# A change to a kernel

A Trainium2 kernel in raw Bass. Each change is traced through the code before it is run; then its result is given, and at the end why.

## The inputs

From the reference program:

~~~python
kernel_name = 'mk_conv_preact_d1_conv_nhwc256_868303'
_drawn_inputs = setup_inputs
def setup_inputs(seed: int = 0):
    np.random.seed(seed)
    _w = jnp.asarray
    def _rec_inputs():
        import jax
        import jax.numpy as jnp
        _gk = jax.random.key(seed)
        x = 7.22e-05 + 1 * jax.random.normal(jax.random.fold_in(_gk, 1), (32, 32, 32, 256), jnp.float32)
        return x
    x = _rec_inputs()
    def _L0_conv_setup():
        import jax, jax.numpy as jnp
        import numpy as np
        C = 256
        key = jax.random.key(seed)
        ks = jax.random.split(key, 9)
        B, H, W = (32, 32, 32)
        s = C ** (-0.5)
        inputs = jax.random.normal(ks[0], (B, H, W, C), jnp.float32)
        Wq = jax.random.normal(ks[1], (C, C), jnp.float32) * s
        Wk = jax.random.normal(ks[2], (C, C), jnp.float32) * s
        Wv = jax.random.normal(ks[3], (C, C), jnp.float32) * s
        Wo = jax.random.normal(ks[4], (C, C), jnp.float32) * s
        bq = jnp.zeros((C,), jnp.float32)
        bk = jnp.zeros((C,), jnp.float32)
        bv = jnp.zeros((C,), jnp.float32)
        bo = jnp.zeros((C,), jnp.float32)
        return {'inputs': inputs, 'Wq': Wq, 'bq': bq, 'Wk': Wk, 'bk': bk, 'Wv': Wv, 'bv': bv, 'Wo': Wo, 'bo': bo}
    _L0_conv_all = _L0_conv_setup()
    _L0_conv_in = {k: v for k, v in _L0_conv_all.items() if k in ('Wq', 'bq', 'Wk', 'bk', 'Wv', 'bv', 'Wo', 'bo', )}
    del _L0_conv_all
    return {
        "x": x,
        "L0_conv_Wq": _L0_conv_in["Wq"],
        "L0_conv_bq": _L0_conv_in["bq"],
        "L0_conv_Wk": _L0_conv_in["Wk"],
        "L0_conv_bk": _L0_conv_in["bk"],
        "L0_conv_Wv": _L0_conv_in["Wv"],
        "L0_conv_bv": _L0_conv_in["bv"],
        "L0_conv_Wo": _L0_conv_in["Wo"],
        "L0_conv_bo": _L0_conv_in["bo"],
    }
def setup_inputs(seed=0):
    import zlib
    import numpy as np
    out = dict(_drawn_inputs(seed))
    spreads = {'L0_conv_bq': (0.0, 0.8),
     'L0_conv_bk': (0.0, 0.8),
     'L0_conv_bv': (0.0, 0.1),
     'L0_conv_bo': (0.0, 0.1)}
    factors = {}
    for name, (base, spread) in spreads.items():
        noise = np.random.default_rng([zlib.crc32(name.encode()), seed]).standard_normal(out[name].shape)
        drawn = base * np.exp(spread * noise) if base else spread * noise
        out[name] = jnp.asarray(drawn.astype(out[name].dtype))
    for name, factor in factors.items():
        out[name] = (out[name] * factor).astype(out[name].dtype)
    return out
~~~

## The kernel

This version passes the check below.

~~~python
from contextlib import ExitStack
import concourse.bass as bass
from concourse import mybir
F32 = mybir.dt.float32
F32R = mybir.dt.float32r
ALU = mybir.AluOpType
ACT = mybir.ActivationFunctionType
AX_X = mybir.AxisListType.X
P = 128
GROUPS = 32
EPS = 1e-5
def attention_kernel(nc, x, x_turned, wq, bq, wk, bk, wv, bv, wo, bo, out):
    B, H, W, C = x.shape
    N = H * W
    T = N // P
    K = C // P
    CH = 2
    Q = N // CH
    TQ = Q // P
    GC = C // GROUPS
    PIECE = 2
    NP = T // PIECE
    SQ = 32
    NQ = P // SQ
    NG = SQ // GC
    QB = Q // SQ
    SB = 4
    VC = C + 2
    SCALE = float(C) ** -0.5
    x_v = x.rearrange("b h w c -> b (h w) c").rearrange("b (p t) c -> b p t c", t=T)
    out_v = out.rearrange("b h w c -> b (h w) c").rearrange("b (p t) c -> b p t c", t=T)
    with ExitStack() as ctx:
        def sb(name, shape, dt=F32):
            return ctx.enter_context(nc.sbuf_tensor(name, shape, dt))
        def sem(name):
            return ctx.enter_context(nc.semaphore(name))
        def banks(name, n):
            return [ctx.enter_context(nc.psum_tensor(f"{name}{i}", [P, 512], F32)) for i in range(n)]
        ps_s = banks("ps_s", SB)
        ps_o = banks("ps_o", TQ)
        ps_g = [ps_o[0], ps_o[1], ps_s[2], ps_s[3]]
        ps_turn = [ps_o[0], ps_o[1], ps_s[2]]
        ps_a, ps_vo, ps_gb, ps_ob = ps_s[0], ps_s[1], ps_s[3], ps_o[3]
        ident = sb("ident", [P, P])
        ones = sb("ones", [P, P])
        minus_half = sb("minus_half", [P, NG])
        a_hi = sb("a_hi", [P, K, C], F32R)
        a_lo = sb("a_lo", [P, K, C], F32R)
        vo_hi = sb("vo_hi", [P, K, C], F32R)
        vo_lo = sb("vo_lo", [P, K, C], F32R)
        g_bias = sb("g_bias", [P, K])
        out_bias = sb("out_bias", [P, C])
        x_t = sb("x_t", [P, K, N])
        h_hi = sb("h_hi", [P, K, N], F32R)
        h_lo = sb("h_lo", [P, K, N], F32R)
        g_hi = sb("g_hi", [P, K, N], F32R)
        g_lo = sb("g_lo", [P, K, N], F32R)
        v_hi = sb("v_hi", [P, T, VC], F32R)
        v_lo = sb("v_lo", [P, T, C], F32R)
        bn_parts = sb("bn_parts", [P, K, 2, 6])
        chan = sb("chan", [P, 2, SQ])
        chan_turned = sb("chan_turned", [P, 2, SQ])
        mean_sum = sb("mean_sum", [P, NG])
        dev = sb("dev", [P, NG, GC])
        dev2 = sb("dev2", [P, NG, GC])
        spread = sb("spread", [P, NG, GC])
        var_sum = sb("var_sum", [P, NG])
        g_var = sb("g_var", [P, NG])
        group_stats = sb("group_stats", [P, 2, NG])
        norm = sb("norm", [P, 2, SQ])
        s_buf = [sb(f"s_buf{c}", [P, T, Q]) for c in range(CH)]
        p_hi = [sb(f"p_hi{c}", [P, T, Q], F32R) for c in range(CH)]
        p_lo = [sb(f"p_lo{c}", [P, T, Q], F32R) for c in range(CH)]
        top2 = sb("top2", [P, 2, Q])
        top_turned = sb("top_turned", [P, Q])
        part_max = sb("part_max", [P, QB])
        parts = sb("parts", [SQ, NQ, QB])
        query_max = sb("query_max", [P, QB])
        row_max = sb("row_max", [P, Q])
        rden = sb("rden", [P, T])
        o_buf = [sb(f"o_buf{c}", [P, TQ, C]) for c in range(CH)]
        raw = s_buf[1][:, 0:4, :].rearrange("p w (k n) -> p w k n", k=K)
        turned = s_buf[1][:, 4:7, :].rearrange("p w (k n) -> p w k n", k=K)
        tail = s_buf[1][:, 7, :]
        bq_col, bv_col = tail[:, 0:K], tail[:, K:2 * K]
        bo_row = tail[0:1, 8:8 + C]
        bv_wide = o_buf[1][:, 0, 0:K * P].rearrange("p (k n) -> p k n", k=K)
        wqk_in = sem("wqk_in")
        wvo_in = sem("wvo_in")
        const_step = sem("const_step")
        w_turned_ps = sem("w_turned_ps")
        w_turned = sem("w_turned")
        bv_ready = sem("bv_ready")
        fold_ps = sem("fold_ps")
        fold_hi = sem("fold_hi")
        fold_done = sem("fold_done")
        x_copied = [sem(f"x_copied{c}") for c in range(CH)]
        xt_landed = [sem(f"xt_landed{k}") for k in range(K)]
        bn_done = sem("bn_done")
        chan_done = sem("chan_done")
        chan_turned_done = sem("chan_turned_done")
        mean_step = sem("mean_step")
        spread_step = sem("spread_step")
        var_done = sem("var_done")
        rstd_done = sem("rstd_done")
        norm_done = sem("norm_done")
        h_done = sem("h_done")
        h_hi_done = sem("h_hi_done")
        h_lo_done = sem("h_lo_done")
        g_ps = sem("g_ps")
        g_hi_done = sem("g_hi_done")
        g_lo_done = sem("g_lo_done")
        v_ps = sem("v_ps")
        v_hi_done = sem("v_hi_done")
        v_lo_done = sem("v_lo_done")
        s_ps = sem("s_ps")
        s_out = sem("s_out")
        top_step = sem("top_step")
        top_turned_done = sem("top_turned_done")
        part_max_done = sem("part_max_done")
        parts_gathered = sem("parts_gathered")
        query_max_done = sem("query_max_done")
        row_max_done = sem("row_max_done")
        diff_done = sem("diff_done")
        p_hi_done = sem("p_hi_done")
        p_done = sem("p_done")
        p_lo_done = sem("p_lo_done")
        o_ps = sem("o_ps")
        rden_done = sem("rden_done")
        o_out = sem("o_out")
        stored = [sem(f"stored{c}") for c in range(CH)]
        block = ctx.enter_context(nc.Block())
        def after(eng, semaphore, value):
            if not isinstance(value, int) or value > 0:
                eng.wait_ge(semaphore, value)
        def nothing(*_):
            pass
        def images(eng, body):
            body(0, True, False)
            with eng.Fori(1, B - 1) as b:
                body(b, False, False)
            body(B - 1, False, True)
        @block.sync
        def _(sp):
            def load_turned(b):
                after(sp, h_lo_done, b * 2)
                for k in range(K):
                    sp.dma_start(x_t[:, k, :], x_turned[b, k * P:(k + 1) * P, :]).then_inc(xt_landed[k], 16)
            def residual(b, c):
                after(sp, x_copied[c], b * 16)
                sp.dma_start(out_v[b, :, c * TQ:(c + 1) * TQ, :],
                             x_v[b, :, c * TQ:(c + 1) * TQ, :]).then_inc(x_copied[c], 16)
            def load_weight(n, w, landed):
                sp.dma_start(raw[:, n, :, :], w.rearrange("(k p) n -> p k n", p=P)).then_inc(landed, 16)
            load_weight(0, wq, wqk_in)
            load_weight(1, wk, wqk_in)
            with nc.allow_non_contiguous_dma(reason="a short vector, once"):
                sp.dma_start(bq_col, bq.rearrange("(k p) -> p k", p=P)).then_inc(wqk_in, 16)
            load_turned(0)
            load_weight(2, wv, wvo_in)
            load_weight(3, wo, wvo_in)
            with nc.allow_non_contiguous_dma(reason="a short vector, once"):
                sp.dma_start(bv_col, bv.rearrange("(k p) -> p k", p=P)).then_inc(wvo_in, 16)
            sp.dma_start(bo_row, bo.rearrange("(a n) -> a n", a=1)).then_inc(wvo_in, 16)
            residual(0, 0)
            residual(0, 1)
            def body(b, first, last):
                if not last:
                    load_turned(b + 1)
                    residual(b + 1, 0)
                    residual(b + 1, 1)
            images(sp, body)
            after(sp, x_copied[0], 16 * B)
            after(sp, x_copied[1], 16 * B)
            after(sp, stored[0], 16 * B)
            after(sp, stored[1], 16 * B)
        @block.gpsimd
        def _(pool):
            pool.memset(ident[:], 0.0).then_inc(const_step, 1)
            pool.memset(chan[:], 0.0).then_inc(const_step, 1)
            pool.memset(ones[:], 1.0).then_inc(const_step, 1)
            pool.memset(minus_half[:], -0.5).then_inc(const_step, 1)
            pool.memset(v_hi[:, :, C:C + 1].bitcast(F32), 1.0).then_inc(const_step, 1)
            pool.memset(v_hi[:, :, C + 1:VC].bitcast(F32), 0.0).then_inc(const_step, 1)
            pool.wait_ge(const_step, 6)
            pool.affine_select(out=ident[:], in_=ident[:], compare_op=ALU.not_equal, fill=1.0, base=0,
                               pattern=[[-1, P]], channel_multiplier=1).then_inc(const_step, 1)
            def store(b, c):
                after(pool, x_copied[c], b * 16 + 16)
                after(pool, o_out, b * 8 + (4 * c + 4))
                pool.dma_start(out_v[b, :, c * TQ:(c + 1) * TQ, :], o_buf[c][:],
                               accum_op=ALU.add).then_inc(stored[c], 16)
            def inverse_std(b):
                pool.wait_ge(var_done, b + 1)
                pool.tensor_tensor(group_stats[:, 1, :], g_var[:], minus_half[:], ALU.pow).then_inc(rstd_done, 1)
            inverse_std(0)
            def body(b, first, last):
                if not first:
                    store(b - 1, 1)
                if not last:
                    inverse_std(b + 1)
                store(b, 0)
            images(pool, body)
            store(B - 1, 1)
        @block.scalar
        def _(act):
            def h_parts(b):
                after(act, s_ps, b * 16)
                for k in range(K):
                    act.wait_ge(h_done, b * 2 + (k + 1))
                    nc.scalar.activation(h_hi[:, k, :], x_t[:, k, :], ACT.Copy).then_inc(h_hi_done, 1)
            def g_part(b, i):
                act.wait_ge(g_ps, b * 4 + (i + 1))
                c, k = i // 2, i % 2
                nc.scalar.activation(g_hi[:, k, c * Q:(c + 1) * Q], ps_g[i][:], ACT.Identity,
                                     bias=g_bias[:, k:k + 1]).then_inc(g_hi_done, 1)
            def v_part(b, i):
                act.wait_ge(v_ps, b * 4 + (i + 1))
                nc.scalar.activation(v_hi[:, 2 * i:2 * i + 2, 0:C], ps_g[i][:].rearrange("p (t n) -> p t n", t=2),
                                     ACT.Copy).then_inc(v_hi_done, 1)
            def scores_out(b, c, m):
                after(act, p_lo_done, b * 8 + (4 * c + m // PIECE + 1 - 8))
                act.wait_ge(s_ps, b * 16 + (8 * c + m + 1))
                nc.scalar.activation(s_buf[c][:, m, :], ps_s[(8 * c + m) % SB][:], ACT.Copy).then_inc(s_out, 1)
            def exponentials_hi(b, c, i):
                rows = slice(i * PIECE, (i + 1) * PIECE)
                if i == 0:
                    after(act, o_ps, b * 8 + (4 * c + 4 - 8))
                act.wait_ge(diff_done, b * 8 + (4 * c + i + 1))
                nc.scalar.activation(p_hi[c][:, rows, :], s_buf[c][:, rows, :], ACT.Exp,
                                     scale=SCALE).then_inc(p_hi_done, 1)
            def exponentials(b, c, i):
                piece = s_buf[c][:, i * PIECE:(i + 1) * PIECE, :]
                nc.scalar.activation(piece, piece, ACT.Exp, scale=SCALE).then_inc(p_done, 1)
            act.wait_ge(fold_ps, 1)
            nc.scalar.activation(a_hi[:], ps_a[:].rearrange("p (k n) -> p k n", k=K), ACT.Copy).then_inc(fold_hi, 1)
            h_parts(0)
            act.wait_ge(fold_ps, 3)
            nc.scalar.activation(vo_hi[:], ps_vo[:].rearrange("p (k n) -> p k n", k=K), ACT.Copy).then_inc(fold_hi, 1)
            act.wait_ge(fold_done, 2)
            for i in range(4):
                g_part(0, i)
            def softmax_beside(b, c, project):
                for i in range(NP - 1):
                    exponentials_hi(b, c, i)
                    if i == 1:
                        project(2)
                    exponentials(b, c, i)
                    if i == 0:
                        project(0)
                        project(1)
                    elif i == 1:
                        project(3)
            def last_exponentials(b, c):
                exponentials_hi(b, c, NP - 1)
                exponentials(b, c, NP - 1)
            def body(b, first, last):
                scores_out(b, 0, 0)
                if not first:
                    last_exponentials(b - 1, 1)
                for m in range(1, T):
                    scores_out(b, 0, m)
                if first:
                    for i in range(4):
                        v_part(b, i)
                softmax_beside(b, 0, nothing if first else (lambda i: v_part(b, i)))
                scores_out(b, 1, 0)
                last_exponentials(b, 0)
                for m in range(1, T):
                    scores_out(b, 1, m)
                if not last:
                    h_parts(b + 1)
                softmax_beside(b, 1, nothing if last else (lambda i: g_part(b + 1, i)))
            images(act, body)
            last_exponentials(B - 1, 1)
        @block.vector
        def _(dve):
            def channel_stats(b):
                for i in range(4):
                    h, k = i // 2, i % 2
                    if h == 0:
                        dve.wait_ge(xt_landed[k], b * 16 + 16)
                    nc.vector.bn_stats(bn_parts[:, k, h, :], x_t[:, k, h * Q:(h + 1) * Q]).then_inc(bn_done, 1)
            def channel_sums(b):
                for k in range(K):
                    nc.vector.bn_aggr(chan[:, :, k], bn_parts[:, k, :, :]).then_inc(chan_done, 1)
            def by_group(buf):
                return buf[:].unsqueeze(2).broadcast_to([P, NG, GC])
            def group_means(b):
                dve.wait_ge(chan_done, b * 2 + 2)
                nc.vector.transpose(chan_turned[:].rearrange("p s c -> p (s c)"),
                                    chan[:].rearrange("p s c -> p (s c)")).then_inc(chan_turned_done, 1)
                dve.wait_ge(chan_turned_done, b + 1)
                nc.vector.tensor_reduce(mean_sum[:], chan_turned[:, 0, :].rearrange("p (g c) -> p g c", c=GC), AX_X,
                                        ALU.add).then_inc(mean_step, 1)
            def group_spread(b):
                dve.wait_ge(mean_step, b * 2 + 1)
                nc.vector.scalar_tensor_tensor(out=dev[:], in0=by_group(mean_sum), scalar=-1.0 / GC,
                                               in1=chan_turned[:, 0, :].rearrange("p (g c) -> p g c", c=GC),
                                               op0=ALU.mult, op1=ALU.add).then_inc(spread_step, 1)
                nc.vector.tensor_scalar(group_stats[:, 0, :], mean_sum[:], 1.0 / GC, None,
                                        ALU.mult).then_inc(mean_step, 1)
                dve.wait_ge(spread_step, b * 4 + 1)
                nc.vector.tensor_tensor(dev2[:], dev[:], dev[:], ALU.mult).then_inc(spread_step, 1)
                dve.wait_ge(spread_step, b * 4 + 2)
                nc.vector.tensor_tensor(spread[:], chan_turned[:, 1, :].rearrange("p (g c) -> p g c", c=GC), dev2[:],
                                        ALU.add).then_inc(spread_step, 1)
            def group_variance(b):
                dve.wait_ge(spread_step, b * 4 + 3)
                nc.vector.tensor_reduce(var_sum[:], spread[:], AX_X, ALU.add).then_inc(spread_step, 1)
                dve.wait_ge(spread_step, b * 4 + 4)
                nc.vector.tensor_scalar(g_var[:], var_sum[:], 1.0 / GC, EPS, ALU.mult, ALU.add).then_inc(var_done, 1)
            def turn_back(b):
                dve.wait_ge(mean_step, b * 2 + 2)
                dve.wait_ge(rstd_done, b + 1)
                nc.vector.transpose(norm[:].rearrange("p s (g c) -> p (s g) c", c=GC),
                                    group_stats[:].rearrange("p s g -> p (s g)").unsqueeze(2)
                                    .broadcast_to([P, 2 * NG, GC])).then_inc(norm_done, 1)
            def normalise(b):
                dve.wait_ge(norm_done, b + 1)
                for k in range(K):
                    nc.vector.tensor_scalar(x_t[:, k, :], x_t[:, k, :], norm[:, 0, k:k + 1], norm[:, 1, k:k + 1],
                                            ALU.subtract, ALU.mult).then_inc(h_done, 1)
            def h_rest(b, k):
                dve.wait_ge(h_hi_done, b * 2 + (k + 1))
                nc.vector.tensor_tensor(h_lo[:, k, :], x_t[:, k, :], h_hi[:, k, :].bitcast(F32),
                                        ALU.subtract).then_inc(h_lo_done, 1)
            def g_rest(b, i):
                c, k = i // 2, i % 2
                cols = slice(c * Q, (c + 1) * Q)
                dve.wait_ge(g_hi_done, b * 4 + (i + 1))
                nc.vector.scalar_tensor_tensor(out=g_lo[:, k, cols], in0=ps_g[i][:], scalar=g_bias[:, k:k + 1],
                                               in1=g_hi[:, k, cols].bitcast(F32), op0=ALU.add,
                                               op1=ALU.subtract).then_inc(g_lo_done, 1)
            def v_rest(b, i):
                dve.wait_ge(v_hi_done, b * 4 + (i + 1))
                nc.vector.tensor_tensor(v_lo[:, 2 * i:2 * i + 2, :], ps_g[i][:].rearrange("p (t n) -> p t n", t=2),
                                        v_hi[:, 2 * i:2 * i + 2, 0:C].bitcast(F32), ALU.subtract).then_inc(v_lo_done, 1)
            def maxima(b, c, step):
                s, top = s_buf[c], top2[:, 0, :]
                left, right, to, tiles = ((s[:, 0:2, :], s[:, 2:4, :], top2[:], 4),
                                          (top2[:], s[:, 4:6, :], top2[:], 6),
                                          (top, top2[:, 1, :], top, 6),
                                          (top, s[:, 6, :], top, 7),
                                          (top, s[:, 7, :], top, 8))[step]
                if step:
                    dve.wait_ge(top_step, b * 10 + (5 * c + step))
                dve.wait_ge(s_out, b * 16 + (8 * c + tiles))
                nc.vector.tensor_tensor(to, left, right, ALU.max).then_inc(top_step, 1)
            def part_maxima(b, c):
                dve.wait_ge(top_step, b * 10 + (5 * c + 5))
                nc.vector.transpose(top_turned[:], top2[:, 0, :]).then_inc(top_turned_done, 1)
                dve.wait_ge(top_turned_done, b * 2 + (c + 1))
                nc.vector.tensor_reduce(part_max[:], top_turned[:].rearrange("p (i k) -> p i k", k=SQ), AX_X,
                                        ALU.max).then_inc(part_max_done, 1)
            def query_maxima(b, c):
                dve.wait_ge(part_max_done, b * 2 + (c + 1))
                for a in range(NQ):
                    nc.vector.tensor_copy(parts[:, a, :], part_max[a * SQ:(a + 1) * SQ, :]).then_inc(parts_gathered, 1)
                dve.wait_ge(parts_gathered, (b * 2 + (c + 1)) * NQ)
                for a in range(NQ):
                    nc.vector.tensor_reduce(query_max[a * SQ:(a + 1) * SQ, :], parts[:].rearrange("p a i -> p i a"),
                                            AX_X, ALU.max).then_inc(query_max_done, 1)
            def row_maxima(b, c):
                dve.wait_ge(query_max_done, (b * 2 + (c + 1)) * NQ)
                nc.vector.transpose(row_max[:].rearrange("p (i k) -> p i k", k=SQ),
                                    query_max[:].unsqueeze(2).broadcast_to([P, QB, SQ])).then_inc(row_max_done, 1)
            def difference(b, c, i):
                piece = s_buf[c][:, i * PIECE:(i + 1) * PIECE, :]
                if i == 0:
                    dve.wait_ge(row_max_done, b * 2 + (c + 1))
                nc.vector.tensor_tensor(piece, piece, row_max[:].unsqueeze(1).broadcast_to([P, PIECE, Q]),
                                        ALU.subtract).then_inc(diff_done, 1)
            def p_rest(b, c, i):
                rows = slice(i * PIECE, (i + 1) * PIECE)
                if i == 0:
                    after(dve, o_ps, b * 8 + (4 * c + 4 - 8))
                dve.wait_ge(p_done, b * 8 + (4 * c + i + 1))
                nc.vector.tensor_tensor(p_lo[c][:, rows, :], s_buf[c][:, rows, :], p_hi[c][:, rows, :].bitcast(F32),
                                        ALU.subtract).then_inc(p_lo_done, 1)
            def finish(b, c, j):
                t = c * TQ + j
                dve.wait_ge(o_ps, b * 8 + (4 * c + j + 1))
                nc.vector.reciprocal(rden[:, t:t + 1], ps_o[j][:, C:C + 1]).then_inc(rden_done, 1)
                if j == 0:
                    dve.wait_ge(fold_done, 4)
                    after(dve, stored[c], b * 16)
                dve.wait_ge(rden_done, b * 8 + (4 * c + j + 1))
                nc.vector.scalar_tensor_tensor(out=o_buf[c][:, j, :], in0=ps_o[j][:, 0:C], scalar=rden[:, t:t + 1],
                                               in1=out_bias[:], op0=ALU.mult, op1=ALU.add).then_inc(o_out, 1)
            def turned_out(n):
                dve.wait_ge(w_turned_ps, n + 1)
                nc.vector.tensor_copy(turned[:, n, :, :],
                                      ps_turn[n][:].rearrange("p (k n) -> p k n", k=K)).then_inc(w_turned, 1)
            def fold_rest(n, hi, lo, ps):
                dve.wait_ge(fold_hi, n + 1)
                nc.vector.tensor_tensor(lo[:], ps[:].rearrange("p (k n) -> p k n", k=K),
                                        hi[:].bitcast(F32), ALU.subtract).then_inc(fold_done, 1)
            turned_out(0)
            turned_out(1)
            channel_stats(0)
            dve.wait_ge(const_step, 7)
            dve.wait_ge(bn_done, 4)
            channel_sums(0)
            fold_rest(0, a_hi, a_lo, ps_a)
            dve.wait_ge(fold_ps, 2)
            nc.vector.tensor_copy(g_bias[:], ps_gb[:, 0:K]).then_inc(fold_done, 1)
            group_means(0)
            group_spread(0)
            group_variance(0)
            turned_out(2)
            dve.wait_ge(wvo_in, 16 * 4)
            dve.wait_ge(const_step, 7)
            for j in range(K):
                nc.vector.tensor_scalar(bv_wide[:, j, :], ones[:], bv_col[:, j:j + 1], None, ALU.mult).then_inc(bv_ready, 1)
            turn_back(0)
            normalise(0)
            for k in range(K):
                h_rest(0, k)
            fold_rest(1, vo_hi, vo_lo, ps_vo)
            dve.wait_ge(fold_ps, 4)
            nc.vector.tensor_copy(out_bias[:], ps_ob[:, 0:C]).then_inc(fold_done, 1)
            for i in range(4):
                g_rest(0, i)
            def softmax_beside(b, c, finish_tile, h_next, project, next_stats, next_sums):
                part_maxima(b, c)
                finish_tile(0)
                query_maxima(b, c)
                finish_tile(1)
                row_maxima(b, c)
                h_next(0)
                h_next(1)
                difference(b, c, 0)
                difference(b, c, 1)
                finish_tile(2)
                difference(b, c, 2)
                next_stats()
                project(0)
                next_sums()
                finish_tile(3)
                project(1)
                p_rest(b, c, 0)
                project(2)
                difference(b, c, 3)
                project(3)
                p_rest(b, c, 1)
                p_rest(b, c, 2)
                p_rest(b, c, 3)
            def body(b, first, last):
                def next_stats():
                    channel_stats(b + 1)
                    dve.wait_ge(bn_done, b * 4 + 8)
                for step in range(5):
                    maxima(b, 0, step)
                if first:
                    next_stats()
                    for i in range(4):
                        v_rest(b, i)
                    channel_sums(b + 1)
                    softmax_beside(b, 0, nothing, nothing, nothing, nothing, nothing)
                elif last:
                    softmax_beside(b, 0, lambda j: finish(b - 1, 1, j), nothing, lambda i: v_rest(b, i),
                                   nothing, nothing)
                else:
                    softmax_beside(b, 0, lambda j: finish(b - 1, 1, j), nothing, lambda i: v_rest(b, i),
                                   next_stats, lambda: channel_sums(b + 1))
                if not last:
                    group_means(b + 1)
                    group_spread(b + 1)
                maxima(b, 1, 0)
                if not last:
                    group_variance(b + 1)
                maxima(b, 1, 1)
                if not last:
                    turn_back(b + 1)
                maxima(b, 1, 2)
                if not last:
                    normalise(b + 1)
                maxima(b, 1, 3)
                maxima(b, 1, 4)
                softmax_beside(b, 1, lambda j: finish(b, 0, j), nothing if last else (lambda k: h_rest(b + 1, k)),
                               nothing if last else (lambda i: g_rest(b + 1, i)), nothing, nothing)
            images(dve, body)
            for j in range(TQ):
                finish(B - 1, 1, j)
        @block.tensor
        def _(pe):
            def product(ps, pairs, sem_done, start=True, stop=True):
                for n, (stationary, moving) in enumerate(pairs):
                    last = nc.tensor.matmul(ps, stationary, moving, start=start and n == 0,
                                            stop=stop and n == len(pairs) - 1)
                if sem_done is not None:
                    last.then_inc(sem_done, 1)
            wq_t, wk_t, wv_t = (turned[:, n, :, :] for n in range(3))
            wo_sb = raw[:, 3, :, :]
            def turn_weight(n):
                for j in range(K):
                    for k in range(K):
                        last = nc.tensor.transpose(ps_turn[n][:, j * C + k * P:j * C + (k + 1) * P],
                                                   raw[:, n, k, j * P:(j + 1) * P], ident[:])
                last.then_inc(w_turned_ps, 1)
            def fold(ps, left_t, right):
                for k in range(K):
                    product(ps[:, k * C:(k + 1) * C],
                            [(left_t[:, j, k * P:(k + 1) * P], right[:, j, :]) for j in range(K)],
                            fold_ps if k == K - 1 else None)
            def project_g(b):
                pe.wait_ge(h_hi_done, b * 2 + 2)
                pe.wait_ge(h_lo_done, b * 2 + 2)
                for i in range(4):
                    c, k = i // 2, i % 2
                    if i < 2:
                        after(pe, o_out, b * 8 + (i + 1 - 8))
                    elif i == 2:
                        after(pe, s_out, b * 16)
                    rows, cols = slice(k * P, (k + 1) * P), slice(c * Q, (c + 1) * Q)
                    product(ps_g[i][:], [(a[:, kk, rows], h[:, kk, cols]) for kk in range(K)
                                             for a, h in ((a_hi, h_hi), (a_hi, h_lo), (a_lo, h_hi))], g_ps)
            def project_v(b):
                for i in range(4):
                    if i < 2:
                        after(pe, o_out, b * 8 + (i + 1 - 4))
                    elif i == 2:
                        pe.wait_ge(s_out, b * 16 + 8)
                    for tt in range(2):
                        cols = slice((2 * i + tt) * P, (2 * i + tt + 1) * P)
                        product(ps_g[i][:, tt * C:(tt + 1) * C],
                                [(h[:, kk, cols], w[:, kk, :]) for kk in range(K)
                                 for h, w in ((h_hi, vo_hi), (h_hi, vo_lo), (h_lo, vo_hi))],
                                v_ps if tt == 1 else None)
            def scores(b, c, m):
                if m == 0:
                    pe.wait_ge(g_lo_done, b * 4 + (2 * c + 2))
                if m in (2, 3):
                    pe.wait_ge(v_lo_done if c else g_lo_done, b * 4 + (m + 1))
                after(pe, s_out, b * 16 + (8 * c + m + 1 - SB))
                rows, cols = slice(m * P, (m + 1) * P), slice(c * Q, (c + 1) * Q)
                product(ps_s[(8 * c + m) % SB][:], [(h[:, kk, rows], g[:, kk, cols]) for kk in range(K)
                                                    for h, g in ((h_hi, g_hi), (h_hi, g_lo), (h_lo, g_hi))], s_ps)
            def attend(b, c, j):
                if j == 0:
                    pe.wait_ge(v_lo_done, b * 4 + 4)
                if j >= 2:
                    after(pe, o_out, b * 8 + (4 * c + j + 1 - 4))
                ps, cols = ps_o[j], slice(j * P, (j + 1) * P)
                for m in range(T):
                    if j == 0 and m % PIECE == 0:
                        pe.wait_ge(p_lo_done, b * 8 + (4 * c + m // PIECE + 1))
                    nc.tensor.matmul(ps[:, 0:VC], p_hi[c][:, m, cols], v_hi[:, m, :], start=m == 0, stop=False)
                    nc.tensor.matmul(ps[:, 0:C], p_hi[c][:, m, cols], v_lo[:, m, :], start=False, stop=False)
                    last = nc.tensor.matmul(ps[:, 0:VC], p_lo[c][:, m, cols], v_hi[:, m, :], start=False,
                                            stop=m == T - 1)
                last.then_inc(o_ps, 1)
            pe.wait_ge(wqk_in, 16 * 3)
            pe.wait_ge(const_step, 7)
            turn_weight(0)
            turn_weight(1)
            pe.wait_ge(w_turned, 2)
            fold(ps_a, wq_t, wk_t)
            for k in range(K):
                product(ps_gb[:, k:k + 1], [(wk_t[:, j, k * P:(k + 1) * P], bq_col[:, j:j + 1]) for j in range(K)],
                        fold_ps if k == K - 1 else None)
            pe.wait_ge(wvo_in, 16 * 4)
            turn_weight(2)
            pe.wait_ge(w_turned, 3)
            fold(ps_vo, wv_t, wo_sb)
            pe.wait_ge(bv_ready, K)
            product(ps_ob[:, 0:C], [(bv_wide[:, j, :], wo_sb[:, j, :]) for j in range(K)]
                    + [(ones[0:1, :], bo_row)], fold_ps)
            pe.wait_ge(fold_done, 2)
            project_g(0)
            pe.wait_ge(fold_done, 4)
            def body(b, first, last):
                for m in range(T):
                    scores(b, 0, m)
                if not first:
                    for j in range(TQ):
                        attend(b - 1, 1, j)
                project_v(b)
                for m in range(T):
                    scores(b, 1, m)
                for j in range(TQ):
                    attend(b, 0, j)
                if not last:
                    project_g(b + 1)
            images(pe, body)
            for j in range(TQ):
                attend(B - 1, 1, j)
_INS = ['x'] + [f'L0_conv_{n}' for n in ('Wq', 'bq', 'Wk', 'bk', 'Wv', 'bv', 'Wo', 'bo')]
_OUTS = [((32, 32, 32, 256), 'float32')]
def kernel(**inputs):
    import numpy as _np
    import concourse.bacc as _bacc
    from concourse import mybir as _mybir
    from concourse.bass_utils import run_bass_kernel_spmd as _run
    nc = _bacc.Bacc("TRN2", target_bir_lowering=False, num_devices=1)
    arrays, args = {}, []
    for name in _INS:
        a = _np.ascontiguousarray(inputs[name])
        arrays[f"in_{name}_dram"] = a
        args.append(nc.dram_tensor(f"in_{name}_dram", a.shape, _mybir.dt.from_np(a.dtype), kind="ExternalInput").ap())
    for i, (shape, dtype) in enumerate(_OUTS):
        dt = _mybir.dt.from_np(_np.dtype(dtype))
        args.append(nc.dram_tensor(f"out_{i}_dram", shape, dt, kind="ExternalOutput").ap())
    B, H, W, C = arrays["in_x_dram"].shape
    x_turned = arrays["in_x_dram"].reshape(B, P, H * W // P, C).transpose(0, 3, 2, 1).reshape(B, C, H * W)
    arrays["in_x_turned_dram"] = _np.ascontiguousarray(x_turned)
    turned = nc.dram_tensor("in_x_turned_dram", x_turned.shape, _mybir.dt.float32, kind="ExternalInput").ap()
    attention_kernel(nc, args[0], turned, *args[1:])
    r = _run(nc, [arrays], core_ids=[0])
    got = tuple(r.results[0][f"out_{i}_dram"] for i in range(len(_OUTS)))
    return got[0]
~~~

## The check

Each version is built for the chip and then run in the instruction-level simulator with its race detector on. The run must end, and the outputs must be finite and agree with the reference within bounds. A version can fail by a data race, a semaphore race, a deadlock, NaN or inf, wrong values, a read of memory that it has not written, or a refusal by the build. The simulator fills memory that was never written with NaN and refuses most reads of bytes that still belong to an earlier tile.

## Change 1, to the kernel above

~~~diff
--- before.py
+++ after.py
@@ -135,11 +135,14 @@
                 eng.wait_ge(semaphore, value)
         def nothing(*_):
             pass
-        def images(eng, body):
+        def images(eng, body, last_image=None):
             body(0, True, False)
             with eng.Fori(1, B - 1) as b:
                 body(b, False, False)
-            body(B - 1, False, True)
+            if last_image is None:
+                body(B - 1, False, True)
+            else:
+                last_image(B - 1)
         @block.sync
         def _(sp):
             def load_turned(b):
@@ -173,7 +176,7 @@
             after(sp, x_copied[0], 16 * B)
             after(sp, x_copied[1], 16 * B)
             after(sp, stored[0], 16 * B)
-            after(sp, stored[1], 16 * B)
+            after(sp, stored[1], 16 * (B - 1 + TQ))
         @block.gpsimd
         def _(pool):
             pool.memset(ident[:], 0.0).then_inc(const_step, 1)
@@ -190,6 +193,11 @@
                 after(pool, o_out, b * 8 + (4 * c + 4))
                 pool.dma_start(out_v[b, :, c * TQ:(c + 1) * TQ, :], o_buf[c][:],
                                accum_op=ALU.add).then_inc(stored[c], 16)
+            def store_last_tiles(b, c):
+                for j in range(TQ):
+                    pool.wait_ge(o_out, b * 8 + (4 * c + j + 1))
+                    pool.dma_start(out_v[b, :, c * TQ + j:c * TQ + j + 1, :], o_buf[c][:, j:j + 1, :],
+                                   accum_op=ALU.add).then_inc(stored[c], 16)
             def inverse_std(b):
                 pool.wait_ge(var_done, b + 1)
                 pool.tensor_tensor(group_stats[:, 1, :], g_var[:], minus_half[:], ALU.pow).then_inc(rstd_done, 1)
@@ -201,7 +209,8 @@
                     inverse_std(b + 1)
                 store(b, 0)
             images(pool, body)
-            store(B - 1, 1)
+            pool.wait_ge(x_copied[1], 16 * B)
+            store_last_tiles(B - 1, 1)
         @block.scalar
         def _(act):
             def h_parts(b):
@@ -271,8 +280,25 @@
                 if not last:
                     h_parts(b + 1)
                 softmax_beside(b, 1, nothing if last else (lambda i: g_part(b + 1, i)))
-            images(act, body)
-            last_exponentials(B - 1, 1)
+            def last_image(b):
+                scores_out(b, 0, 0)
+                last_exponentials(b - 1, 1)
+                for m in range(1, T):
+                    scores_out(b, 0, m)
+                scores_out(b, 1, 0)
+                scores_out(b, 1, 1)
+                scores_out(b, 1, 2)
+                for i in range(NP):
+                    exponentials_hi(b, 0, i)
+                    exponentials(b, 0, i)
+                    scores_out(b, 1, 3 + i)
+                scores_out(b, 1, 7)
+                for i in range(4):
+                    v_part(b, i)
+                for i in range(NP):
+                    exponentials_hi(b, 1, i)
+                    exponentials(b, 1, i)
+            images(act, body, last_image)
         @block.vector
         def _(dve):
             def channel_stats(b):
@@ -480,7 +506,48 @@
                 maxima(b, 1, 4)
                 softmax_beside(b, 1, lambda j: finish(b, 0, j), nothing if last else (lambda k: h_rest(b + 1, k)),
                                nothing if last else (lambda i: g_rest(b + 1, i)), nothing, nothing)
-            images(dve, body)
+            def last_image(b):
+                for step in range(5):
+                    maxima(b, 0, step)
+                part_maxima(b, 0)
+                query_maxima(b, 0)
+                row_maxima(b, 0)
+                difference(b, 0, 0)
+                difference(b, 0, 1)
+                difference(b, 0, 2)
+                p_rest(b, 0, 0)
+                difference(b, 0, 3)
+                p_rest(b, 0, 1)
+                p_rest(b, 0, 2)
+                maxima(b, 1, 0)
+                maxima(b, 1, 1)
+                p_rest(b, 0, 3)
+                for step in range(2, 5):
+                    maxima(b, 1, step)
+                part_maxima(b, 1)
+                finish(b - 1, 1, 0)
+                query_maxima(b, 1)
+                finish(b - 1, 1, 1)
+                row_maxima(b, 1)
+                finish(b - 1, 1, 2)
+                difference(b, 1, 0)
+                finish(b - 1, 1, 3)
+                v_rest(b, 0)
+                difference(b, 1, 1)
+                v_rest(b, 1)
+                v_rest(b, 2)
+                difference(b, 1, 2)
+                v_rest(b, 3)
+                p_rest(b, 1, 0)
+                difference(b, 1, 3)
+                finish(b, 0, 0)
+                p_rest(b, 1, 1)
+                finish(b, 0, 1)
+                p_rest(b, 1, 2)
+                p_rest(b, 1, 3)
+                finish(b, 0, 2)
+                finish(b, 0, 3)
+            images(dve, body, last_image)
             for j in range(TQ):
                 finish(B - 1, 1, j)
         @block.tensor
@@ -516,36 +583,38 @@
                     rows, cols = slice(k * P, (k + 1) * P), slice(c * Q, (c + 1) * Q)
                     product(ps_g[i][:], [(a[:, kk, rows], h[:, kk, cols]) for kk in range(K)
                                              for a, h in ((a_hi, h_hi), (a_hi, h_lo), (a_lo, h_hi))], g_ps)
-            def project_v(b):
+            def project_v(b, scores_done=8):
                 for i in range(4):
                     if i < 2:
                         after(pe, o_out, b * 8 + (i + 1 - 4))
                     elif i == 2:
-                        pe.wait_ge(s_out, b * 16 + 8)
+                        pe.wait_ge(s_out, b * 16 + scores_done)
                     for tt in range(2):
                         cols = slice((2 * i + tt) * P, (2 * i + tt + 1) * P)
                         product(ps_g[i][:, tt * C:(tt + 1) * C],
                                 [(h[:, kk, cols], w[:, kk, :]) for kk in range(K)
                                  for h, w in ((h_hi, vo_hi), (h_hi, vo_lo), (h_lo, vo_hi))],
                                 v_ps if tt == 1 else None)
-            def scores(b, c, m):
+            def scores(b, c, m, ahead_of_v=False):
                 if m == 0:
                     pe.wait_ge(g_lo_done, b * 4 + (2 * c + 2))
-                if m in (2, 3):
+                if m in (2, 3) and not ahead_of_v:
                     pe.wait_ge(v_lo_done if c else g_lo_done, b * 4 + (m + 1))
                 after(pe, s_out, b * 16 + (8 * c + m + 1 - SB))
                 rows, cols = slice(m * P, (m + 1) * P), slice(c * Q, (c + 1) * Q)
                 product(ps_s[(8 * c + m) % SB][:], [(h[:, kk, rows], g[:, kk, cols]) for kk in range(K)
                                                     for h, g in ((h_hi, g_hi), (h_hi, g_lo), (h_lo, g_hi))], s_ps)
-            def attend(b, c, j):
-                if j == 0:
+            def attend(b, c, j, by_piece=False, last_block=False):
+                if j == 0 and not by_piece:
                     pe.wait_ge(v_lo_done, b * 4 + 4)
-                if j >= 2:
+                if j >= 2 or last_block:
                     after(pe, o_out, b * 8 + (4 * c + j + 1 - 4))
                 ps, cols = ps_o[j], slice(j * P, (j + 1) * P)
                 for m in range(T):
                     if j == 0 and m % PIECE == 0:
                         pe.wait_ge(p_lo_done, b * 8 + (4 * c + m // PIECE + 1))
+                        if by_piece:
+                            pe.wait_ge(v_lo_done, b * 4 + (m // PIECE + 1))
                     nc.tensor.matmul(ps[:, 0:VC], p_hi[c][:, m, cols], v_hi[:, m, :], start=m == 0, stop=False)
                     nc.tensor.matmul(ps[:, 0:C], p_hi[c][:, m, cols], v_lo[:, m, :], start=False, stop=False)
                     last = nc.tensor.matmul(ps[:, 0:VC], p_lo[c][:, m, cols], v_hi[:, m, :], start=False,
@@ -583,9 +652,18 @@
                     attend(b, 0, j)
                 if not last:
                     project_g(b + 1)
-            images(pe, body)
-            for j in range(TQ):
-                attend(B - 1, 1, j)
+            def last_image(b):
+                for m in range(T):
+                    scores(b, 0, m)
+                for m in range(T):
+                    scores(b, 1, m, True)
+                for j in range(TQ):
+                    attend(b - 1, 1, j)
+                project_v(b, 16)
+                for c in range(CH):
+                    for j in range(TQ):
+                        attend(b, c, j, c == 0, c == 1)
+            images(pe, body, last_image)
 _INS = ['x'] + [f'L0_conv_{n}' for n in ('Wq', 'bq', 'Wk', 'bk', 'Wv', 'bv', 'Wo', 'bo')]
 _OUTS = [((32, 32, 32, 256), 'float32')]
 def kernel(**inputs):
~~~

### Trace

1. Hunks in order.
 - `images` gains `last_image`.
 - SP's final wait on `stored[1]` becomes `16 * (B - 1 + TQ)`.
 - Pool gains `store_last_tiles`, four one-tile accumulating DMAs after `x_copied[1] >= 16 * B`.
 - ACT, DVE and PE get a `last_image` order for b = 31.
 - `project_v` takes `scores_done`, `scores` takes `ahead_of_v`, and `attend` takes `by_piece` and `last_block`.
 - The trailing `last_exponentials(B - 1, 1)` and the PE loop of `attend(B - 1, 1, j)` move into `last_image`. DVE keeps its trailing `finish(B - 1, 1, j)`.

2. Constants: T=8, CH=2, Q=512, TQ=4, NP=4, SB=4, B=32. `ps_g` = ps_o0, ps_o1, ps_s2, ps_s3. Write b=31 with bases s:=16b, o:=8b, v:=4b.

3. PE scores in the last image. `scores(b,0,m)`, m=2,3, waits `g_lo_done` v+3, v+4, as before. `scores(b,1,m,True)` waits `s_out` s+8+m-3, so m=0 waits s+5, m=7 waits s+12. Does dropping the `v_lo_done` wait expose ps_s2 or ps_s3? V is now projected after all the scores, so those banks hold scores only, and the `s_out` waits cover them. `g_lo_done` v+4 at m=0 was met earlier.

4. ACT order: scores_out(0,0), last exponentials of (30,1), scores_out(0,1..7), scores_out(1,0..2), then exp(0,i) with scores_out(1,3+i) for i=0..3, then scores_out(1,7). `scores_out(b,1,m)` waits `p_lo_done` at o+4+m//2+1-8 = o-3+m//2, the pieces of (30,1). m=0 needs o-3 and m=7 needs o. Those p_rest instructions end DVE's image-30 body, before its last image. Their input `p_done` (30,1,3) comes from ACT's last_exponentials(b-1,1), already issued. Good.

5. Increment order on shared counters. `p_done`/`p_hi_done`/`diff_done` run c=0 pieces 0..3 then c=1 pieces 0..3. DVE differences are (0,0),(0,1),(0,2),(0,3), then c=1 in order. `p_lo_done` is (0,0..3) then (1,0..3). `s_out` is m ordered for c=0 then c=1. `top_step` for c=0 is steps 0-4, then c=1 steps 0-4. The counts match.

6. `o_ps` increments on PE: attend(30,1,0..3) gives o-3..o; then (31,0) gives o+1..o+4; then (31,1) gives o+5..o+8. `o_out` on DVE: finish(b-1,1,0..3) gives o-3..o, finish(b,0,j) gives o+1..o+4, and the trailing finish gives o+5..o+8. `rden_done` follows the same order.

7. Gates on p buffers. `exponentials_hi(b,0,0)` waits `o_ps` o+4-8=o-4, which is attend(30,0,3). DVE p_rest(b,0,0) waits the same. c=1 waits o+8-8 = o, attend(30,1,3). On PE, attend(30,1) comes before any need of p from image 31. Good.

8. PE's queue is in order: scores(31,1,7) must finish before attend(30,1). It waits s+12, that is scores_out(1,3), which ACT issues after exponentials_hi(0,0) and exponentials(0,0). Could that cycle?
 - exponentials_hi(0,0) needs `diff_done` o+1. DVE reaches difference(0,0) after maxima(0), part, query and row maxima, with no finish between. Fine.
 - scores(1,4) needs s_out s+9, scores(1,5) s+10, scores(1,6) s+11, scores(1,7) s+12. ACT's scores_out(1,3) needs s_ps s+12, which needs scores(1,3), itself waiting s+8. Fine.
 - ACT i=1 to i=3 need differences 1..3. DVE places p_rest(0,0) before difference(0,3); it needs p_done o+1, which exp(0,0) provides. p_rest(0,1) and (0,2) need exp 1 and 2. maxima(1,0) waits s_out s+8+4 and is met by scores_out(1,3) after i=0. maxima(1,1) needs s+14, scores_out(1,5), i=2. p_rest(0,3) needs exp 3.
 - maxima steps 2 to 4 need s+14, s+15, s+16: the outputs at 6 and 7, after i=3. scores_out(1,7) needs s_ps s+16, and PE had s_out s+12. Fine.

9. DVE part_maxima(1), then finish(30,1,0), waits o_ps o-3. PE attend(30,1,0) has `v_lo_done` 4*30+4 and p_lo_done of image 30, met. j>=2 waits `o_out` at 8*30+4+j+1-4: j=2 needs 243, j=3 needs 244, which are finish(30,0,2) and (30,0,3), done in image 30. Banks ps_o0/ps_o1 at j=0,1: ordered earlier through project_g(31), whose ps_g0/1 waits and g_lo gates precede. project_g(31) wrote ps_o0/1, and scores waited g_lo_done v+4. ACT readers are chained through g_hi into g_lo. Closed.

10. project_v(31,16): i=0 waits o_out o-3, i=1 waits o-2: finish(30,1,0), (30,1,1). i=2 waits s_out s+16, covering the ps_s2/3 readers at m=6,7; all c=1 scores are out. ACT v_part follows scores_out(1,7), waiting v_ps v+1.., while DVE v_rest(0) comes after finish(30,1,3), with no reverse dependence. v_hi is overwritten by v_part: its old reader is attend(30,1,3). Does v_ps order it? project_v follows attend(30,1) in PE order, and matmuls complete in order per the Trainium skill's TensorE page, so v_ps v+1 implies completion. v_lo likewise, through v_hi_done.

11. ACT softmax(1): exponentials_hi(1,0) needs difference(1,0), which DVE issues after finish(30,1,2); PE supplies that before project_v. exp 0 precedes p_rest(1,0), after v_rest(3), fed by v_part(3). DVE difference(1,0) in s_buf[1] needs row_max: row_max was last read by difference(0,3), on the same engine. Is DVE WAR on `row_max`, `parts`, `top2` changed? No: DVE's own waits on `top_turned_done`, `part_max_done`, `parts_gathered` and `query_max_done` order each reuse, as in the old order. difference(1,i) is also a same-engine write over bytes read by maxima, behind those waits. The ACT scores_out writer of s_buf[1] is covered by s_out s+16, awaited at maxima step 4.

12. s_buf[0] and DVE: p_rest(0,i) reads after p_done. ACT's exp overwrites after its own exponentials_hi read, in order as before. query_maxima follows maxima here with finishes absent for c=0; each link has its own wait.

13. attend(31,0,j): `by_piece` j=0 waits p_lo o+1..4 and v_lo v+1..v+4. Piece i of V covers tiles 2i, 2i+1, exactly what m=2i, 2i+1 reads. At j=0 ps_o0 gets its first matmul once v_lo v+1 (v_rest(0) read ps_o0) arrives. Its o_out ordering: finish(30,1,0) precedes project_v. At j=1, ps_o1 was read by v_rest(1), and v_lo v+4 was awaited in j=0. j=2 waits o_out o+3-4 = o-1, finish(30,1,2); j=3 waits o, finish(30,1,3). DVE issues both before v_rest(0). Good.

14. attend(31,1,j) with `last_block`: waits o_out o+4+j+1-4 = o+1+j, finish(31,0,j). j=0 waits finish(0,0), which DVE issues after difference(1,3), before p_rest(1,1). finish(b,0,1) needs o_ps o+2; PE's attend(0,1) is before attend(1,0). attend(1,0) needs p_lo o+5..o+8; p_rest(1,3) comes before finish(0,2). attend(1,2) needs finish(0,2), issued next. Without `last_block`, banks 0 and 1 would lack that gate; project_g no longer intervenes, and here it is supplied. No cycle.

15. o_buf gates. finish(30,1,0) waits stored[1] >= 480, that is 30 stores; Pool's image-30 body issued store(29,1), the 30th. finish(31,0,0) waits stored[0] >= 496, store(30,0), Pool body 30. finish(31,1,0) waits stored[1] >= 496, store(30,1) in Pool body 31: before store(31,0), and its o_out o is finish(30,1,3). Good.

16. Stores: the tile DMA for j waits o_out o+5+j. Increments share `stored[1]`; final total 31*16+4*16 = 560 = 16*(31+4), matching SP. Are partial waits ambiguous? DVE's wait for 496 needs all 31 earlier; tile store 0 is issued only after finish(31,1,0), which itself waited 496. Four in flight together are met only by their full total. Each names a disjoint DRAM range, rows of 1 KiB; source `o_buf[1][:, j:j+1, :]` matches [128,1,256]. x_copied[1] 512 is awaited first. The slices are legal accumulating DMAs from Pool.

17. Static indices: `b` = 31 is an int, so `after` works. Psum collision between DVE reading ps_o0 in finish(0,0) and PE writing ps_o1 is a different bank. ACT v_part(i) with DVE v_rest(i) are ordered by v_hi_done. DVE reading ps_g0 at v_rest(0) while PE attends waits v+1. Project_v i=0 against finish is gated in step 10. ps_s2 during v_part: no scores remain.

18. The riskiest new access is attend(31,1,0) and (31,1,1) overwriting ps_o0 and ps_o1 straight after the c=0 block, closed by `if j >= 2 or last_block`. The three new engine orders mesh with no cycle and every counter's total matches. The forecast is a pass, with residual doubt over a subtle race-detector ordering.

Verdict before the run: it passes the check (chance of passing: 90 in 100).

### Result

The version passed the check. It also gave the right result on a Trainium2 chip.

## Why change 1 passed

A near version failed with a data race:

~~~text
PsumBankConflict: PSUM bank conflict (core 0): PE WRITE(ps_o0) and the earlier DVE READ(ps_o0) both use PSUM bank 4, partitions 0-31, and nothing orders them: the earlier instruction is DVE instruction #2904 and engine PE is only synchronized with DVE instructions through #2901.
[cut]
~~~

From that version to this one:

~~~diff
--- before.py
+++ after.py
@@ -605,8 +605,8 @@
                 product(ps_s[(8 * c + m) % SB][:], [(h[:, kk, rows], g[:, kk, cols]) for kk in range(K)
                                                     for h, g in ((h_hi, g_hi), (h_hi, g_lo), (h_lo, g_hi))], s_ps)
-            def attend(b, c, j, by_piece=False):
+            def attend(b, c, j, by_piece=False, last_block=False):
                 if j == 0 and not by_piece:
                     pe.wait_ge(v_lo_done, b * 4 + 4)
-                if j >= 2:
+                if j >= 2 or last_block:
                     after(pe, o_out, b * 8 + (4 * c + j + 1 - 4))
                 ps, cols = ps_o[j], slice(j * P, (j + 1) * P)
@@ -663,5 +663,5 @@
                 for c in range(CH):
                     for j in range(TQ):
-                        attend(b, c, j, c == 0)
+                        attend(b, c, j, c == 0, c == 1)
             images(pe, body, last_image)
 _INS = ['x'] + [f'L0_conv_{n}' for n in ('Wq', 'bq', 'Wk', 'bk', 'Wv', 'bv', 'Wo', 'bo')]
~~~

The tightest place is PE's step from `attend(31,0,j)` to `attend(31,1,j)`, which reuses `ps_o[j]`. In the kernel before the change, `softmax_beside` put `finish_tile(3)` ahead of `p_rest(b, c, 0)`. The `p_lo_done` wait of `attend(31,1,0)` therefore covered all four `finish(31,0,j)` reads, although `j >= 2` left banks 0 and 1 of `ps_o` without an `o_out` wait.

The new DVE order puts `p_rest(b, 1, 0)` before `finish(b, 0, 0)`. Without `last_block`, the last DVE instruction that the first matmul of `attend(31,1,0)` waits for is that `p_rest`, o+5 in `p_lo_done` with o = 248; its `v_lo_done` wait was met earlier.

The line `if j >= 2 or last_block:` makes it wait for `o_out` o+1, the end of `finish(31,0,0)`. For j=1 it is o+2, though `attend(31,1,0)` has by then waited for `p_lo_done` o+8, `p_rest(31,1,3)`, which DVE issues after `finish(31,0,1)`.

The near version lacked `last_block`. Its message names a PE write of `ps_o0` against DVE read #2904, with PE synchronized only through #2901. The read is likely in `finish(31,0,0)` and #2901 likely the `p_rest` that fed the wait. The only differing lines supply this wait.

The deciding rule is in the message and the Trainium skill's PSUM page: PE and DVE accesses to one bank and quadrant must be ordered. The added wait closes no cycle: `finish(31,0,0)` needs `attend(31,0,0)`, earlier on PE, the store of block (30,0), and the DVE instructions before it, none of which needs a matmul of `attend(31,1,j)`.

The trace in hindsight. The forecast was right. Step 14 decided it: `attend(31,1,j)` waits `o_out` o+1+j, which is `finish(31,0,j)`, and it says banks 0 and 1 would otherwise lack that gate. The near version's run shows the fault for bank 0 (`ps_o0`). For bank 1 the `o_out` wait is also missing without `last_block`, but the `p_lo_done` o+8 wait of `attend(31,1,0)` already covers `finish(31,0,1)`, so step 18 overstates the risk for `attend(31,1,1)`.

Step 14 is false in "project_g no longer intervenes": `if not last: project_g(b + 1)` never ran between the last two blocks. What protected them was `finish_tile(3)` before `p_rest(b, c, 0)`, and this is what changed.

The simulator pass settles step 18's "residual doubt over a subtle race-detector ordering". No step rested on left-out lines.

To carry over. When the order of instructions on one engine is changed, check each PSUM bank whose reuse was protected only because its reader stood before the instruction another engine waits for. Here moving `p_rest` ahead of `finish` made an explicit `o_out` wait necessary.
